# A change to a kernel

A Trainium2 kernel in raw Bass. Each change is traced through the code before it is run; then its result is given, and at the end why.

## The inputs

From the reference program:

~~~python
kernel_name = 'mk_hybrid_d2_jaxref_r8_2e1caf'
~~~

The reference program's inputs, by name, type and shape:

~~~text
L0_attn_a_x: float32 [4, 1024, 128]
L0_attn_a_q_w: float32 [128, 128]
L0_attn_a_q_b: float32 [128]
L0_attn_a_k_w: float32 [128, 128]
L0_attn_a_k_b: float32 [128]
L0_attn_a_v_w: float32 [128, 128]
L0_attn_a_v_b: float32 [128]
L0_attn_a_o_w: float32 [128, 128]
L0_attn_a_o_b: float32 [128]
L0_attn_b_gamma: float32 [128]
L0_attn_b_w_q: float32 [128, 1024]
L0_attn_b_w_kv: float32 [128, 2048]
L0_attn_b_w_out: float32 [1024, 128]
L0_attn_b_null_kv: float32 [2, 16, 1, 64]
L0_ffn_router_kernel_DE: float32 [128, 8]
L0_ffn_kernel_gating_EDF: float32 [8, 128, 256]
L0_ffn_kernel_up_EDF: float32 [8, 128, 256]
L0_ffn_kernel_down_EFD: float32 [8, 256, 128]
L1_attn_a_wq: float32 [128, 128]
L1_attn_a_bq: float32 [128]
L1_attn_a_wk: float32 [128, 128]
L1_attn_a_bk: float32 [128]
L1_attn_a_wv: float32 [128, 128]
L1_attn_a_bv: float32 [128]
L1_attn_a_wo: float32 [128, 128]
L1_attn_a_bo: float32 [128]
L1_attn_b_Wq: float32 [128, 128]
L1_attn_b_bq: float32 [128]
L1_attn_b_Wk: float32 [2, 128, 128]
L1_attn_b_bk: float32 [2, 128]
L1_attn_b_Wv: float32 [2, 128, 128]
L1_attn_b_bv: float32 [2, 128]
L1_attn_b_Wo: float32 [128, 128]
L1_attn_b_bo: float32 [128]
L1_attn_b_ln_g: float32 [128]
L1_attn_b_ln_b: float32 [128]
L1_ffn_input_ids: int32 [2, 64]
L1_ffn_gate_w: float32 [16, 128]
L1_ffn_gate_b: float32 [16]
L1_ffn_w13: float32 [16, 128, 128]
L1_ffn_w2: float32 [16, 128, 64]
L1_ffn_w13_s: float32 [128, 128]
L1_ffn_w2_s: float32 [128, 64]
~~~

## The kernel

This version passes the check below. Parts that the changes do not touch are left out, as marked.

~~~python
from contextlib import ExitStack
import concourse.bass as bass
from concourse import mybir
F32 = mybir.dt.float32
BF16 = mybir.dt.bfloat16
ALU = mybir.AluOpType
ACT = mybir.ActivationFunctionType
AX = mybir.AxisListType
P = 128
B, S, D = 4, 1024, 128
TT = S // P
HALF = 512
NH = 16
DH = D // NH
WH = 64
GH = 4
GROUPS = NH // GH
# ... lines 18 to 20 left out
BETA, THR, SPIKE_STEPS = 0.95, 1.0, 4
EPS = 1e-5
LIN_N = 512
LIN_K = 2
def hybrid_kernel(nc, A, out):
    ctx = ExitStack()
    with ctx:
        def sb(name, shape, dt=F32):
            return ctx.enter_context(nc.sbuf_tensor(name, shape, dt))
        sems = {}
        def sem(name):
            if name not in sems:
                sems[name] = ctx.enter_context(nc.semaphore(name))
            return sems[name]
        def end_stage(*names):
            nc.all_engine_barrier()
            for name in names:
                nc.sync.sem_clear(sem(name))
            nc.all_engine_barrier()
        ps = ctx.enter_context(nc.psum_tensor("ps", [P, 8, HALF], F32))
        ident = sb("ident", [P, P])
        head_mask = sb("head_mask", [P, NH])
        pair_mask = sb("pair_mask", [P, 2])
# ... lines 44 to 56 left out
        xT = sb("xT", [P, S])
        stats = sb("stats", [P, TT, 6])
        meanvar = sb("meanvar", [P, TT, 2])
# ... lines 60 to 90 stand in the diff
            per = HALF // w
            k = -(-n // per)
            return ps[:, bank:bank + k, :].rearrange("p k (t w) -> p (k t) w", w=w)[:, 0:n, :]
        def layer_norm(src, dst):
            st, mv, pw, nd, tp, ev = (sem(n) for n in ("ln_stats", "ln_meanvar", "ln_pow", "ln_rows", "ln_transposed", "ln_evacuated"))
# ... lines 96 to 110 left out
                def _(pool):
                    pool.wait_ge(mv, TT + 1)
                    pool.tensor_tensor(rstd[:, :], rstd[:, :], half_neg[:, :], ALU.pow).then_inc(pw, 1)
                @block.tensor
                def _(pe):
                    for t in range(TT):
                        pe.wait_ge(nd, t + 1)
                        pe.transpose(tiles_of(0)[:, t, :], dst[:, t, :], ident[:, :]).then_inc(tp, 1)
                @block.scalar
                def _(act):
                    for k in range(2):
                        act.wait_ge(tp, 4 * k + 4)
                        act.activation(xT[:, k * HALF:(k + 1) * HALF], ps[:, k, :], ACT.Copy).then_inc(ev, 1)
            end_stage("ln_stats", "ln_meanvar", "ln_pow", "ln_rows", "ln_transposed", "ln_evacuated")
        def rows_out(srcT, weights, bias_rows, first_bank=2):
# ... lines 126 to 143 left out
        def lif_projections():
            mm, cur, ch = sem("lp_products"), sem("lp_current"), sem("lp_chain")
            with nc.Block() as block:
# ... lines 147 to 156 left out
                def _(act):
                    for n, b in enumerate(("a_qb", "a_kb")):
                        act.wait_ge(mm, 2 * n + 2)
                        act.activation(qT[:, n, :].rearrange("p (k c) -> p k c", k=2), ps[:, 2 * n:2 * n + 2, :],
                                       ACT.Identity, bias=W[b][:, 0:1]).then_inc(cur, 1)
                @block.vector
                def _(dve):
# ... lines 164 to 169 left out
                    def neurons(c, counts):
# ... lines 171 to 176 left out
                        for step in range(2, SPIKE_STEPS + 1):
                            chained(dve.scalar_tensor_tensor(out=counts, in0=mem, scalar=THR, in1=counts,
                                                             op0=ALU.is_gt, op1=ALU.add))
                            if step < SPIKE_STEPS:
                                chained(dve.scalar_tensor_tensor(out=nxt, in0=mem, scalar=BETA, in1=c,
                                                                 op0=ALU.mult, op1=ALU.add))
# ... lines 183 to 191 stand in the diff
                    neurons(kT[:, 0, :], kT[:, 1, :])
                    chained(dve.tensor_copy(v_rows[:, :, 0:D], kT[:, 1, :].rearrange("p (t d) -> p t d", d=D)))
            end_stage("lp_products", "lp_current", "lp_chain")
# ... lines 195 to 201 left out
        def narrow_post(g):
            tp, ch = sem("np_transposed"), sem("np_chain")
            with nc.Block() as block:
                @block.tensor
                def _(pe):
                    for hh in range(GH):
                        for j in range(2):
                            pe.transpose(tiles_of(0)[:, 2 * hh + j, :], outT[:, hh, j * P:(j + 1) * P],
                                         ident[:, :]).then_inc(tp, 1)
                @block.vector
                def _(dve):
                    for hh in range(GH):
# ... lines 214 to 218 left out
                        dst = o_rows[:, :, bass.ds(g * (GH * DH) + hh * DH, DH)].rearrange("p (c j) w -> p c j w", j=2)
# ... lines 220 to 222 left out
        def lif_heads(g):
            qh, vh, sc, ex, pv, oe = (sem(n) for n in ("lh_query", "lh_value", "lh_scores", "lh_exp", "lh_sums", "lh_out"))
            scale = 1.0 / (SPIKE_STEPS * SPIKE_STEPS) / float(DH) ** 0.5
            with nc.Block() as block:
                @block.vector
                def _(dve):
                    for hh in range(GH + 1):
# ... lines 230 to 236 stand in the diff
                            dve.tensor_copy(outT[:, hh - 1, 0:256], ps[:, 6, 0:256]).then_inc(oe, 1)
                @block.gpsimd
                def _(pool):
                    for hh in range(GH):
                        if hh < 2:
                            pool.memset(v_head[:, hh, :, DH:32], 0.0).then_inc(vh, 1)
                            pool.wait_ge(vh, 3 * hh + 1)
# ... lines 244 to 273 left out
                def _(act):
                    for hh in range(GH):
                        if hh >= 2:
                            act.wait_ge(pv, hh - 1)
                        for kt in range(TT):
                            u = TT * hh + kt
                            act.wait_ge(sc, u + 1)
# ... lines 281 to 403 stand in the diff
            todo = (("c_qw", "c_qb", "c_qrw", "c_qrb", qT), ("c_kw", "c_kb", "c_krw", "c_krb", kT))
            with nc.Block() as block:
                @block.sync
                def _(sp):
                    sp.dma_start(cos_t, A["cos"]).then_inc(sem("rp_tables"), 16)
                    sp.dma_start(sin_t, A["sin"]).then_inc(sem("rp_tables"), 16)
# ... lines 410 to 422 left out
                def _(dve):
# ... lines 424 to 434 left out
                    dve.tensor_scalar(qT[:, 0, :], qT[:, 0, :], scale, None, ALU.mult).then_inc(ro, 1)
                    dve.wait_ge(mm, 8 + TT)
                    dve.tensor_tensor(v_rows[:, :, 0:D], tiles_of(4),
                                      W["c_vb"][:, :].unsqueeze(1).broadcast_to([P, TT, D]), ALU.add).then_inc(ro, 1)
                @block.gpsimd
                def _(pool):
# ... lines 441 to 467 stand in the diff
                @block.tensor
                def _(pe):
                    for c in range(n_blocks):
                        for t in range(TT):
                            pe.transpose(tiles_of(2 * c)[:, t, :], o_rows[:, t, c * P:(c + 1) * P],
                                         ident[:, :]).then_inc(tp, 1)
# ... lines 474 to 483 left out
        SHIFT = 64
        HB = 4
        RING = 4
        AHEAD = TT + 3
        q_scratch = nc.dram_tensor("q_scratch", [NH, PROD, DH, S], BF16, kind="Internal").ap()
        k_scratch = nc.dram_tensor("k_scratch", [NH, PROD, DH, S], BF16, kind="Internal").ap()
        parts = big[:, 4096:4096 + 3072].bitcast(BF16).rearrange("p (n c) -> p n c", c=S)
        rest = big[:, 7168:7168 + 1024]
# ... lines 492 to 497 stand in the diff
        eye8 = sb("eye8", [P, TT, TT])
        ident_bf = sb("ident_bf", [P, P], BF16)
# ... lines 500 to 641 left out
                def _(pool):
                    for h in range(NH - HB):
                        pool.wait_ge(sc, TT * (h + 1))
                        pool.memset(q_ops[SHIFT:SHIFT + TT, h % HB, :], 0.0).then_inc(sem("ra_cleared"), 1)
            end_stage(*names, "ra_loaded", "ra_cleared")
        def rows_of_heads():
            tp, ch = sem("np_transposed"), sem("np_chain")
            rec = row_rec_all
            with nc.Block() as block:
# ... lines 651 to 659 left out
                def _(dve):
                    for h in range(NH):
                        dve.wait_ge(tp, 4 * (h // 2) + 4)
                        part = tiles_of(0, n=16)[:, 2 * (h % 8):2 * (h % 8) + 2, :].rearrange("p j (c w) -> p c j w", w=32)
                        r = rec[:, h, :].rearrange("p (c j) -> p c j", j=2)
                        dve.reciprocal(r, part[:, :, :, DH]).then_inc(ch, 1)
                        dve.wait_ge(ch, 2 * h + 1)
                        dst = o_rows[:, :, h * DH:(h + 1) * DH].rearrange("p (c j) w -> p c j w", j=2)
                        dve.tensor_tensor(dst, part[:, :, :, 0:DH], r.unsqueeze(3).broadcast_to([P, 4, 2, DH]),
# ... lines 669 to 740 stand in the diff
                        part = ps[:, hh, :].rearrange("p (j c w) -> p c j w", j=4, c=2)
# ... lines 742 to 752 stand in the diff
            other = vals.unsqueeze(2).broadcast_to([P, TT, n_e, n_e])
            own = vals.unsqueeze(3).broadcast_to([P, TT, n_e, n_e])
# ... lines 755 to 772 left out
                def _(pe):
                    for t in range(TT):
                        last = pe.matmul(lg[:, t, :], xT[:, t * P:(t + 1) * P], W["m_router"][:, :], start=True, stop=True)
                    last.then_inc(mm, 1)
# ... lines 777 to 868 left out
                def _(pe):
                    for t in range(TT):
                        last = pe.matmul(lg[:, t, :], xT[:, t * P:(t + 1) * P], W["n_router"][:, :], start=True, stop=True)
                    last.then_inc(mm, 1)
                @block.scalar
                def _(act):
                    act.wait_ge(mm, 1)
                    act.activation(r_a[:, :, :], lg, ACT.Exp, scale=-1.0).then_inc(ex, 1)
# ... lines 877 to 977 left out
                def _(pool):
                    ws = [W["l_qw"][:, :]] + [W[w][:, k * D:(k + 1) * D] for w in ("l_kw", "l_vw") for k in range(LIN_K)]
                    for n, w in enumerate(ws):
                        pool.tensor_tensor(lin_w[:, n, :], w, ident[:, :], ALU.add).then_inc(wi, 1)
# ... lines 982 to 1034 left out
        with nc.Block() as block:
            @block.sync
            def _(sp):
# ... lines 1038 to 1045 left out
                sp.wait_ge(sem("weights_in"), 16 * (len(const) + len(resident)))
            @block.gpsimd
            def _(pool):
                pool.memset(half_neg[:, :], -0.5).then_inc(sem("half_set"), 1)
            @block.vector
            def _(dve):
# ... lines 1052 to 1057 stand in the diff
                def _(sp):
                    sp.dma_start(x[:, :, :], x_in[b]).then_inc(sem("x_in"), 16)
                    sp.wait_ge(sem("x_in"), 16)
# ... lines 1061 to 1068 left out
            layer_norm(x, xn)
            router_first()
            experts_first()
# ... lines 1072 to 1087 stand in the diff
            layer_norm(x, xn)
            rope_projections()
# ... lines 1090 to 1107 left out
                def _(sp):
                    sp.dma_start(x_out[b], x[:, :, :]).then_inc(sem("x_out"), 16)
                    sp.wait_ge(sem("x_out"), 16)
# ... lines 1111 to 1128 left out
def _layout(np, i):
# ... lines 1130 to 1137 left out
    a["a_vb"], a["a_ob"] = rows(i["L0_attn_a_v_b"]), rows(i["L0_attn_a_o_b"])
    a["m_router"] = i["L0_ffn_router_kernel_DE"]
    a["m_gate"] = i["L0_ffn_kernel_gating_EDF"].transpose(1, 0, 2).reshape(D, E0 * F0)
# ... lines 1141 to 1147 stand in the diff
    for k in "qkvo":
        a[f"c_{k}w"] = i[f"L1_attn_a_w{k}"].T
# ... lines 1150 to 1180 left out
~~~

## The check

Each version is built for the chip and then run in the instruction-level simulator with its race detector on. The run must end, and the outputs must be finite and agree with the reference within bounds. A version can fail by a data race, a semaphore race, a deadlock, NaN or inf, wrong values, a read of memory that it has not written, or a refusal by the build. The simulator fills memory that was never written with NaN and refuses most reads of bytes that still belong to an earlier tile.

## Change 1, to the kernel above

~~~diff
--- before.py
+++ after.py
@@ -60,31 +60,28 @@
         rstd = sb("rstd", [P, TT])
         qT = sb("qT", [P, 2, S])
         kT = sb("kT", [P, 2, S])
-        qc = sb("qc", [P, S], BF16)
-        kc = sb("kc", [P, S], BF16)
         v_rows = sb("v_rows", [P, TT, 256])
         q_head = sb("q_head", [P, 2, S])
         q_head_bf = sb("q_head_bf", [P, 2, S], BF16)
-        v_head = sb("v_head", [P, 2, TT, WH])
-        probs = sb("probs", [P, 2, S + 8])
-        probsT = sb("probsT", [P, 2, TT, S])
-        null_probs = sb("null_probs", [P, GH, TT])
-        neg_max = sb("neg_max", [P, GH, TT])
-        row_sum = sb("row_sum", [P, GH, TT])
+        v_head = sb("v_head", [P, 2, TT, 32])
         row_rec = sb("row_rec", [P, GH, TT])
-        outT = sb("outT", [P, GH, HALF])
-        o_rows = sb("o_rows", [P, TT, 256])
+        BIG = 24064
+        big = sb("big", [P, BIG])
+        probsT = big[:, 0:2 * TT * S].rearrange("p (a t s) -> p a t s", a=2, t=TT)
+        outT = big[:, 2 * TT * S:2 * TT * S + GH * HALF].rearrange("p (h c) -> p h c", h=GH)
+        o_rows = big[:, 20480:20480 + TT * 256].rearrange("p (t c) -> p t c", c=256)
+        counts = big[:, 22528:22528 + S].bitcast(BF16).rearrange("p (n c) -> p n c", c=S)
+        qc, kc = counts[:, 0, :], counts[:, 1, :]
         lifm, lift = q_head[:, 0, :], q_head[:, 1, :]
         o_tmp = q_head[:, :, :].rearrange("p a (t c) -> p (a t) c", c=256)
         r_s = sb("r_s", [P, TT])
         r_r = sb("r_r", [P, TT])
-        big = probsT[:, :, :, :].rearrange("p a t s -> p (a t s)")
         r_cmp = big[:, 0:TT * E1 * E1]
         r_eq = big[:, TT * E1 * E1:2 * TT * E1 * E1]
         act_g = big[:, 4096:4096 + 2 * HALF].rearrange("p (a n) -> p a n", a=2)
         fuse = big[:, 5120:5120 + 4 * HALF].rearrange("p (a n) -> p a n", a=4)
         r_a, r_b, r_c, r_w = (big[:, 10240 + k * P:10240 + (k + 1) * P].rearrange("p (t e) -> p t e", e=E1) for k in range(4))
-        cos_t, sin_t = probs[:, 0, 0:S], probs[:, 1, 0:S]
+        cos_t, sin_t = q_head[:, 0, :], q_head[:, 1, :]
         x_in = A["x"].rearrange("b (t p) d -> b p t d", p=P)
         x_out = out.rearrange("b (t p) d -> b p t d", p=P)
         def tiles_of(bank, n=TT, w=P):
@@ -183,9 +180,9 @@
                                 chained(dve.scalar_tensor_tensor(out=mem, in0=mem, scalar=THR, in1=nxt,
                                                                  op0=ALU.is_gt, op1=ALU.subtract, reverse1=True))
                     dve.wait_ge(cur, 1)
-                    neurons(qT[:, 0, :], qc[:, :])
+                    neurons(qT[:, 0, :], qc)
                     dve.wait_ge(cur, 2)
-                    neurons(qT[:, 1, :], kc[:, :])
+                    neurons(qT[:, 1, :], kc)
                     dve.wait_ge(mm, 4 + TT)
                     chained(dve.tensor_tensor(kT[:, 0, :].rearrange("p (t d) -> p t d", d=D), tiles_of(4),
                                               W["a_vb"][:, :].unsqueeze(1).broadcast_to([P, TT, D]), ALU.add))
@@ -230,7 +227,7 @@
                         if hh < GH:
                             if hh >= 2:
                                 dve.wait_ge(sc, TT * (hh - 1))
-                            dve.tensor_scalar(q_head_bf[:, hh % 2, :], qc[:, :], head_mask[:, bass.ds(g * GH + hh, 1)],
+                            dve.tensor_scalar(q_head_bf[:, hh % 2, :], qc, head_mask[:, bass.ds(g * GH + hh, 1)],
                                               None, ALU.mult).then_inc(qh, 1)
                         if hh >= 1:
                             dve.wait_ge(pv, hh)
@@ -281,123 +278,6 @@
                             act.activation(probsT[:, hh % 2, kt, :].rearrange("p (k c) -> p k c", k=2),
                                            ps[:, 2 * (u % 2):2 * (u % 2) + 2, :], ACT.Exp, scale=scale).then_inc(ex, 1)
             end_stage("lh_query", "lh_value", "lh_scores", "lh_exp", "lh_sums", "lh_out")
-        def softmax_heads(g, width, q_of, k_of, mask_of, null_of, value_head, value_sums, sums_bank, out_cols):
-            names = ("sh_query", "sh_value", "sh_scores", "sh_max", "sh_exp", "sh_transposed", "sh_evac_act",
-                     "sh_evac_dve", "sh_sums", "sh_out", "sh_null")
-            qh, vh, sc, mx, ex, tp, ea, ed, pv, oe, nu = (sem(n) for n in names)
-            wide = width > S
-            banks = 3 if wide else 2
-            units = GH * TT
-            def scores_of(u):
-                return ps[:, banks * (u % 2):banks * (u % 2) + banks, :].rearrange("p k c -> p (k c)")[:, 0:width]
-            with nc.Block() as block:
-                @block.tensor
-                def _(pe):
-                    def transposes(u):
-                        pe.wait_ge(ex, u + 1)
-                        for half in range(2):
-                            if u > 0 or half:
-                                pe.wait_ge(ed if half == 0 else ea, u if half == 0 else u + 1)
-                            for j in range(4):
-                                mm = pe.transpose(ps[:, 7, j * P:(j + 1) * P],
-                                                  probs[:, u % 2, (4 * half + j) * P:(4 * half + j + 1) * P], ident[:, :])
-                            mm.then_inc(tp, 1)
-                            if half == 0:
-                                between(u)
-                    def between(u):
-                        hh, qt = divmod(u, TT)
-                        if hh >= 1:
-                            sums(hh - 1, qt)
-                    def sums(hh, kt):
-                        if kt == 0:
-                            pe.wait_ge(vh, hh + 1)
-                            pe.wait_ge(ea, TT * (hh + 1))
-                            pe.wait_ge(ed, TT * (hh + 1))
-                            if hh >= 1:
-                                pe.wait_ge(oe, hh)
-                        mm = value_sums(pe, hh, kt)
-                        if kt == TT - 1:
-                            mm.then_inc(pv, 1)
-                    for u in range(units + 1):
-                        if u < units:
-                            hh, qt = divmod(u, TT)
-                            if qt == 0:
-                                pe.wait_ge(qh, hh + 1)
-                            if u >= 2:
-                                pe.wait_ge(ex, u - 1)
-                            for k in range(2):
-                                mm = pe.matmul(scores_of(u)[:, k * HALF:(k + 1) * HALF],
-                                               q_head[:, hh % 2, qt * P:(qt + 1) * P],
-                                               k_of(hh)[:, k * HALF:(k + 1) * HALF], start=True, stop=True)
-                            if wide:
-                                mm = pe.matmul(scores_of(u)[:, S:S + 1], q_head[:, hh % 2, qt * P:(qt + 1) * P],
-                                               null_of(hh), start=True, stop=True)
-                            mm.then_inc(sc, 1)
-                        if u >= 1:
-                            transposes(u - 1)
-                    for kt in range(TT):
-                        sums(GH - 1, kt)
-                @block.vector
-                def _(dve):
-                    def query_head(hh):
-                        if hh >= 2:
-                            dve.wait_ge(sc, TT * (hh - 1))
-                        dve.tensor_scalar(q_head[:, hh % 2, :], q_of(hh), mask_of(hh), None, ALU.mult).then_inc(qh, 1)
-                    query_head(0)
-                    query_head(1)
-                    for u in range(units + 1):
-                        hh, qt = divmod(u, TT)
-                        if u < units:
-                            dve.wait_ge(sc, u + 1)
-                            dve.tensor_reduce(neg_max[:, hh, qt:qt + 1], scores_of(u), AX.X, ALU.max,
-                                              negate=True).then_inc(mx, 1)
-                        if u >= 1:
-                            ph, pq = divmod(u - 1, TT)
-                            if pq == 0 and ph >= 2:
-                                dve.wait_ge(pv, ph - 1)
-                            dve.wait_ge(tp, 2 * u)
-                            dve.tensor_copy(probsT[:, ph % 2, 4:8, pq * P:(pq + 1) * P],
-                                            ps[:, 7, :].rearrange("p (j c) -> p j c", c=P)).then_inc(ed, 1)
-                        if qt == 0 and 1 <= hh < GH - 1:
-                            query_head(hh + 1)
-                        if hh >= 2 and qt == 0:
-                            dve.wait_ge(pv, hh - 1)
-                            dve.tensor_copy(outT[:, hh - 2, 0:out_cols], ps[:, sums_bank, 0:out_cols]).then_inc(oe, 1)
-                    for hh in range(GH - 1, GH):
-                        dve.wait_ge(pv, hh + 1)
-                        dve.tensor_copy(outT[:, hh, 0:out_cols], ps[:, sums_bank, 0:out_cols]).then_inc(oe, 1)
-                @block.scalar
-                def _(act):
-                    for u in range(units + 1):
-                        hh, qt = divmod(u, TT)
-                        if u < units:
-                            act.wait_ge(mx, u + 1)
-                            if u >= 2:
-                                act.wait_ge(tp, 2 * (u - 1))
-                                if wide:
-                                    act.wait_ge(nu, u - 1)
-                            act.activation(probs[:, u % 2, 0:width], scores_of(u), ACT.Exp,
-                                           bias=neg_max[:, hh, qt:qt + 1],
-                                           accum_out=row_sum[:, hh, qt:qt + 1]).then_inc(ex, 1)
-                        if u >= 1:
-                            ph, pq = divmod(u - 1, TT)
-                            if pq == 0 and ph >= 2:
-                                act.wait_ge(pv, ph - 1)
-                            act.wait_ge(tp, 2 * u - 1)
-                            act.activation(probsT[:, ph % 2, 0:4, pq * P:(pq + 1) * P],
-                                           ps[:, 7, :].rearrange("p (j c) -> p j c", c=P), ACT.Copy).then_inc(ea, 1)
-                @block.gpsimd
-                def _(pool):
-                    for hh in range(GH):
-                        if hh >= 2:
-                            pool.wait_ge(pv, hh - 1)
-                        value_head(pool, hh).then_inc(vh, 1)
-                        if wide:
-                            for qt in range(TT):
-                                u = TT * hh + qt
-                                pool.wait_ge(ex, u + 1)
-                                pool.tensor_copy(null_probs[:, hh, qt:qt + 1], probs[:, u % 2, S:S + 1]).then_inc(nu, 1)
-            end_stage(*names)
         def rope_projections():
             mm, ra, ro = sem("rp_products"), sem("rp_parts"), sem("rp_done")
             scale = float(DH) ** -0.5
@@ -441,27 +321,6 @@
                     for hh in range(2):
                         pool.memset(v_head[:, hh, :, DH:32], 0.0).then_inc(ro, 1)
             end_stage("rp_products", "rp_parts", "rp_done", "rp_tables")
-        def scaled_post(g):
-            tp, ch = sem("np_transposed"), sem("np_chain")
-            with nc.Block() as block:
-                @block.tensor
-                def _(pe):
-                    for hh in range(GH):
-                        for j in range(2):
-                            pe.transpose(tiles_of(0)[:, 2 * hh + j, :], outT[:, hh, j * P:(j + 1) * P],
-                                         ident[:, :]).then_inc(tp, 1)
-                @block.vector
-                def _(dve):
-                    dve.reciprocal(row_rec[:, :, :], row_sum[:, :, :]).then_inc(ch, 1)
-                    dve.wait_ge(ch, 1)
-                    for hh in range(GH):
-                        dve.wait_ge(tp, 4 * (hh // 2) + 4)
-                        part = tiles_of(0)[:, 2 * hh:2 * hh + 2, :].rearrange("p j (c w) -> p c j w", w=32)
-                        rec = row_rec[:, hh, :].rearrange("p (c j) -> p c j", j=2)
-                        dst = o_rows[:, :, bass.ds(g * (GH * DH) + hh * DH, DH)].rearrange("p (c j) w -> p c j w", j=2)
-                        dve.tensor_tensor(dst, part[:, :, :, 0:DH], rec.unsqueeze(3).broadcast_to([P, 4, 2, DH]),
-                                          ALU.mult).then_inc(ch, 1)
-            end_stage("np_transposed", "np_chain")
         def transposed_rows(n_blocks):
             tp, ev = sem("tr_transposed"), sem("tr_evacuated")
             with nc.Block() as block:
@@ -492,6 +351,12 @@
         q_ops = big[:, 8192:8192 + 2048].bitcast(BF16).rearrange("p (n c) -> p n c", c=S)
         k_ops = big[:, 10240:10240 + 2048].bitcast(BF16).rearrange("p (n c) -> p n c", c=S)
         ring = big[:, 12288:12288 + RING * S].rearrange("p (n c) -> p n c", c=S)
+        w_ops = big[:, 16384:16384 + 7680].bitcast(BF16).rearrange("p (n c) -> p n c", c=S)
+        wideT = big[:, 0:NH * HALF].rearrange("p (h c) -> p h c", c=HALF)
+        w_parts = big[:, 8192:8192 + 3072].bitcast(BF16).rearrange("p (n c) -> p n c", c=S)
+        rest2 = big[:, 11264:12288].rearrange("p (n c) -> p n c", c=HALF)
+        v_pair = v_rows[:, :, :].rearrange("p t c -> p (t c)").rearrange("p (a t c) -> p a t c", a=2, c=P)
+        key_acc, shift_rows = kT, q_head_bf
         half_max = sb("half_max", [P, 2, TT, 2])
         max_bf = sb("max_bf", [P, 2, TT], BF16)
         shift_z = sb("shift_z", [P, 2, TT, TT], BF16)
@@ -669,72 +534,313 @@
                                           ALU.mult).then_inc(ch, 1)
             end_stage("np_transposed", "np_chain")
         row_rec_all = sb("row_rec_all", [P, NH, TT])
-        bq_w = sb("bq_w", [P, 256])
-        bk_w = sb("bk_w", [P, 256])
-        bv_w = sb("bv_w", [P, 256])
-        bo_w = sb("bo_w", [P, 2, D])
-        bn_k = sb("bn_k", [P, 2])
-        bn_v = sb("bn_v", [P, 256])
-        def wide_projections(g):
-            wl, mm, ev = sem("wp_weights"), sem("wp_products"), sem("wp_done")
+        WB = 3
+        q12 = w_ops[:, 0:WB, :]
+        q13 = w_ops[:, WB:2 * WB, :]
+        k11 = w_ops[:, 2 * WB:3 * WB, :]
+        k22 = w_ops[:, 3 * WB:4 * WB, :]
+        k31 = w_ops[:, 4 * WB:5 * WB, :]
+        PLACES = ((q12, 0, 0), (q12, 1, 1), (q13, 0, 0), (q13, 1, 2),
+                  (k11, 0, 3), (k11, 1, 3), (k22, 0, 4), (k22, 1, 4), (k31, 0, 5), (k31, 1, 3))
+        pair_w = sb("pair_w", [P, 2, 3, P])
+        null_v = sb("null_v", [P, 256])
+        out_w = sb("out_w", [P, 2, D])
+        null_map = sb("null_map", [P, NH])
+        null_scores = sb("null_scores", [P, TT, NH])
+        max_all = sb("max_all", [P, NH, TT], BF16)
+        raw_max = sb("raw_max", [P, 2, TT])
+        key_sums = sb("key_sums", [P, NH, TT])
+        null_all = sb("null_all", [P, NH, TT])
+        ones_f = sb("ones_f", [P, P])
+        ones_bf = sb("ones_bf", [P, P], BF16)
+        WIDE_SCALE = float(WH) ** -0.5
+        def null_keys():
+            ld, bl, mm = sem("nk_loaded"), sem("nk_blocks"), sem("nk_products")
+            wqT = big[:, 0:NH // 2 * D].rearrange("p (a d) -> p a d", d=D)
+            nk = big[:, 1024:1024 + NH // 2]
+            blocks = big[:, 2048:2048 + NH].rearrange("p (a j) -> p a j", j=2)
             with nc.Block() as block:
                 @block.sync
                 def _(sp):
-                    sp.dma_start(bq_w[:, :], A["b_qw"][:, bass.ds(g * 256, 256)]).then_inc(wl, 16)
-                    sp.dma_start(bk_w[:, :], A["b_kvw"][:, bass.ds(g * 256, 256)]).then_inc(wl, 16)
-                    sp.dma_start(bv_w[:, :], A["b_kvw"][:, bass.ds(g * 256 + 1024, 256)]).then_inc(wl, 16)
-                    sp.dma_start(bo_w[:, :, :], A["b_ow"][:, bass.ds(g * 2, 2), :]).then_inc(wl, 16)
-                    sp.dma_start(bn_k[:, :], A["b_nk"][:, bass.ds(g * 2, 2)]).then_inc(wl, 16)
-                    sp.dma_start(bn_v[:, :], A["b_nv"][:, bass.ds(g * 256, 256)]).then_inc(wl, 16)
-                @block.tensor
-                def _(pe):
-                    pe.wait_ge(wl, 96)
-                    for c in range(2):
-                        for n, w in enumerate((bq_w, bk_w)):
-                            if c:
-                                pe.wait_ge(ev, n + 1)
+                    sp.dma_start(wqT, A["b_qwT"]).then_inc(ld, 16)
+                    sp.dma_start(nk, A["b_nk"]).then_inc(ld, 16)
+                @block.vector
+                def _(dve):
+                    dve.memset(ones_f[:, :], 1.0).then_inc(bl, 1)
+                    dve.memset(ones_bf[:, :], 1.0).then_inc(bl, 1)
+                    dve.wait_ge(ld, 32)
+                    dve.tensor_tensor(blocks, nk.unsqueeze(2).broadcast_to([P, NH // 2, 2]),
+                                      pair_mask[:, :].unsqueeze(1).broadcast_to([P, NH // 2, 2]), ALU.mult).then_inc(bl, 1)
+                    dve.wait_ge(mm, 1)
+                    dve.tensor_copy(null_map[:, :], ps[:, 0, 0:NH]).then_inc(bl, 1)
+                @block.tensor
+                def _(pe):
+                    pe.wait_ge(bl, 3)
+                    for a in range(NH // 2):
+                        mm_ = pe.matmul(ps[:, 0, 2 * a:2 * a + 2], wqT[:, a, :], blocks[:, a, :], start=True, stop=True)
+                    mm_.then_inc(mm, 1)
+            end_stage("nk_loaded", "nk_blocks", "nk_products")
+        def wide_heads():
+            names = ("wa_chunk", "wa_part1", "wa_rest", "wa_part2", "wa_part3", "wa_values", "wa_kept",
+                     "wa_loaded", "wa_null", "wa_first", "wa_max", "wa_combined", "wa_shift", "wa_turned", "wa_shifted",
+                     "wa_scores", "wa_exp", "wa_sums", "wa_out", "wa_added", "wa_key_sums", "wa_zeroed", "wa_null_kept")
+            wl = [sem("wa_weights_even"), sem("wa_weights_odd")]
+            (ck, p1, rs, p2, p3, vv, kp, ld, nl, fs, mx, cb, zs, tn, sh, sc, ex, pv, oe, ad, ks, zr, nk) = (sem(n) for n in names)
+            units = NH * TT
+            pairs = NH // 2
+            turned = ps[0:TT, 7, :].bitcast(BF16)
+            AT = {-22: 0, -21: 1, -20: 2, -18: 3, -12: 4, -10: 5}
+            START = -22
+            def chunks_at(n):
+                return [(i, c) for o, c in AT.items() for i in range(pairs) if 2 * TT * i + o == n]
+            slots = range(START, units + 3)
+            with nc.Block() as block:
+                @block.sync
+                def _(sp):
+                    def weights(i):
+                        if i >= 2:
+                            sp.wait_ge(ck, 6 * (i - 1))
+                        sp.dma_start(pair_w[:, i % 2, :, :], A["b_pw"][:, i, :, :]).then_inc(wl[i % 2], 16)
+                    weights(0)
+                    weights(1)
+                    for h in range(NH):
+                        i, j = divmod(h, 2)
+                        if h >= WB:
+                            sp.wait_ge(sc, TT * (h - WB + 1))
+                        for n, (dst, half, part) in enumerate(PLACES):
+                            done = 4 * i + (2 if part < 3 else 4)
+                            sp.wait_ge((p1, p2, p3)[part % 3], done)
+                            sp.dma_start(dst[WH * half:WH * half + WH, h % WB, :], w_parts[WH * j:WH * j + WH, part, :]).then_inc(ld, 16)
+                        sp.wait_ge(ld, 16 * len(PLACES) * (h + 1))
+                        sp.nop().then_inc(sem("wa_operands"), 1)
+                        if j == 1 and i + 2 < pairs:
+                            weights(i + 2)
+                @block.tensor
+                def _(pe):
+                    readers_of_7 = []
+                    def bank7(*readers):
+                        for signal, count in readers_of_7:
+                            pe.wait_ge(signal, count)
+                        readers_of_7[:] = readers
+                    def chunk(i, c):
+                        if c == 0:
+                            pe.wait_ge(wl[i % 2], 16 * (i // 2 + 1))
+                        if c < 4:
+                            bank7((p1, 4 * i + c + 1), (rs, 4 * i + c + 1))
+                        else:
+                            bank7((vv, 2 * i + c - 3))
+                        if c < 4:
+                            pe.matmul(ps[:, 7, :], pair_w[:, i % 2, c // 2, :], xT[:, (c % 2) * HALF:(c % 2 + 1) * HALF],
+                                      start=True, stop=True).then_inc(ck, 1)
+                        else:
+                            for t in range(4):
+                                k = 4 * (c - 4) + t
+                                mm = pe.matmul(ps[:, 7, t * P:(t + 1) * P], xT[:, k * P:(k + 1) * P], pair_w[:, i % 2, 2, :],
+                                               start=True, stop=True)
+                            mm.then_inc(ck, 1)
+                    def first_scores(m, half):
+                        h, qt = divmod(m, TT)
+                        if qt == 0 and half == 0:
+                            pe.wait_ge(sem("wa_operands"), h + 1)
+                        if m >= 1:
+                            pe.wait_ge(mx, 2 * (m - 1) + half + 1)
+                        pe.matmul(ps[:, half, :], q12[:, h % WB, qt * P:(qt + 1) * P],
+                                  k11[:, h % WB, half * HALF:(half + 1) * HALF], start=True, stop=True).then_inc(fs, 1)
+                    def turn(h):
+                        pe.wait_ge(zs, h + 1)
+                        bank7((sh, h + 1))
+                        for t in range(TT):
+                            mm = pe.transpose(turned[:, t * P:(t + 1) * P], shift_z[:, h % 2, t, :], ident_bf[:, :])
+                        mm.then_inc(tn, 1)
+                    def sums(n):
+                        h, kt = divmod(n, TT)
+                        if kt == 0:
+                            pe.wait_ge(vv, 2 * (h // 2) + 2)
+                            if h >= 1:
+                                pe.wait_ge(oe, h)
+                        pe.wait_ge(ex, n + 1)
+                        for c in range(2):
+                            mm = pe.matmul(ps[WH * c:WH * c + WH, 6, :], v_pair[:, (h // 2) % 2, kt, WH * (h % 2):WH * (h % 2) + WH],
+                                           ring[:, n % RING, HALF * c:HALF * c + HALF], start=(kt == 0), stop=(kt == TT - 1))
+                        mm.then_inc(pv, 1)
+                    def across(h):
+                        pe.wait_ge(ad, (TT - 1) * (h + 1))
+                        bank7((kp, h + 1))
+                        for t in range(TT):
+                            mm = pe.matmul(ps[:, 7, t:t + P], key_acc[:, h % 2, t * P:(t + 1) * P], ones_f[:, :], start=True, stop=True)
+                        mm.then_inc(ks, 1)
+                    bank7((nk, 1))
+                    for t in range(TT):
+                        mm = pe.matmul(tiles_of(7, w=NH)[:, t, :], xT[:, t * P:(t + 1) * P], null_map[:, :], start=True, stop=True)
+                    mm.then_inc(nl, 1)
+                    for n in slots:
+                        m = n + AHEAD
+                        for i, c in chunks_at(n):
+                            chunk(i, c)
+                        if 0 <= m < units:
+                            first_scores(m, 0)
+                        if 0 <= n < units:
+                            h, kt = divmod(n, TT)
+                            if kt == 0:
+                                pe.wait_ge(sh, h + 1)
+                            if n >= 2:
+                                pe.wait_ge(ex, n - 1)
+                            keys = [o[:, h % WB, kt * P:(kt + 1) * P] for o in (k11, k22, k31)] + [ones_bf[:, :]]
+                            queries = [o[:, h % WB, :] for o in (q12, q12, q13)] + [shift_rows[:, h % 2, :]]
                             for k in range(2):
-                                pe.matmul(ps[:, 2 * n + k, :], w[:, c * P:(c + 1) * P], xT[:, k * HALF:(k + 1) * HALF],
-                                          start=True, stop=True).then_inc(mm, 1)
-                    for t in range(TT):
-                        pe.matmul(tiles_of(4, w=256)[:, t, :], xT[:, t * P:(t + 1) * P], bv_w[:, :],
-                                  start=True, stop=True).then_inc(mm, 1)
+                                for s, (kk, qq) in enumerate(zip(keys, queries)):
+                                    mm = pe.matmul(ps[:, 2 + 2 * (n % 2) + k, :], kk, qq[:, k * HALF:(k + 1) * HALF],
+                                                   start=(s == 0), stop=(s == 3))
+                            mm.then_inc(sc, 1)
+                        if 0 <= m < units:
+                            first_scores(m, 1)
+                        if m >= TT and m % TT == 0 and m // TT <= NH:
+                            turn(m // TT - 1)
+                        if 2 <= n < units + 2:
+                            sums(n - 2)
+                        if n >= TT + 1 and n % TT == 1:
+                            across(n // TT - 1)
+                @block.vector
+                def _(dve):
+                    def chunk(i, c):
+                        if c < 4:
+                            g = 4 * i + c
+                            dve.wait_ge(ck, 6 * i + c + 1)
+                            dve.wait_ge(p1, g + 1)
+                            if g >= 2:
+                                dve.wait_ge(p3, g - 1)
+                            dve.tensor_tensor(rest2[:, g % 2, :], ps[:, 7, :], w_parts[:, 3 * (c // 2), (c % 2) * HALF:(c % 2 + 1) * HALF],
+                                              ALU.subtract).then_inc(rs, 1)
+                    dve.memset(shift_rows[:, :, :], 0.0).then_inc(zr, 1)
+                    dve.wait_ge(nl, 1)
+                    dve.tensor_copy(null_scores[:, :, :], tiles_of(7, w=NH)).then_inc(nk, 1)
+                    for n in slots:
+                        m = n + AHEAD
+                        for i, c in chunks_at(n):
+                            chunk(i, c)
+                        if 0 <= m < units:
+                            h, qt = divmod(m, TT)
+                            for half in range(2):
+                                dve.wait_ge(fs, 2 * m + half + 1)
+                                dve.tensor_reduce(half_max[:, h % 2, qt, half:half + 1], ps[:, half, :], AX.X, ALU.max).then_inc(mx, 1)
+                            if qt == TT - 1:
+                                dve.wait_ge(mx, 2 * m + 2)
+                                dve.tensor_reduce(raw_max[:, h % 2, :], half_max[:, h % 2, :, :], AX.X, ALU.max).then_inc(cb, 1)
+                                dve.wait_ge(cb, 2 * h + 1)
+                                if h == 0:
+                                    dve.wait_ge(nk, 1)
+                                dve.tensor_tensor(max_all[:, h, :], raw_max[:, h % 2, :], null_scores[:, :, h], ALU.max).then_inc(cb, 1)
+                                dve.wait_ge(cb, 2 * h + 2)
+                                if h >= 2:
+                                    dve.wait_ge(tn, h - 1)
+                                dve.scalar_tensor_tensor(out=shift_z[:, h % 2, :, :],
+                                                         in0=max_all[:, h, :].unsqueeze(1).broadcast_to([P, TT, TT]), scalar=-1.0,
+                                                         in1=eye8[:, :, :], op0=ALU.mult, op1=ALU.mult).then_inc(zs, 1)
+                        if 1 <= n <= units:
+                            h, kt = divmod(n - 1, TT)
+                            if kt >= 1:
+                                if kt == 1 and h >= 2:
+                                    dve.wait_ge(ks, h - 1)
+                                dve.wait_ge(ex, n)
+                                if kt >= 2:
+                                    dve.wait_ge(ad, (TT - 1) * h + kt - 1)
+                                first = ring[:, (n - 2) % RING, :] if kt == 1 else key_acc[:, h % 2, :]
+                                dve.tensor_tensor(key_acc[:, h % 2, :], first, ring[:, (n - 1) % RING, :], ALU.add).then_inc(ad, 1)
+                        if n >= TT + 1 and n % TT == 1:
+                            h = n // TT - 1
+                            dve.wait_ge(ks, h + 1)
+                            dve.tensor_copy(key_sums[:, h, :], ps[:, 7, 0:TT]).then_inc(kp, 1)
                 @block.scalar
                 def _(act):
-                    for c in range(2):
-                        for n, (dst, s) in enumerate(((qT, float(WH) ** -0.5), (kT, 1.0))):
-                            act.wait_ge(mm, 4 * c + 2 * n + 2)
-                            act.activation(dst[:, c, :].rearrange("p (k c) -> p k c", k=2), ps[:, 2 * n:2 * n + 2, :],
-                                           ACT.Copy, scale=s).then_inc(ev, 1)
-                @block.vector
-                def _(dve):
-                    dve.wait_ge(mm, 8 + TT)
-                    dve.tensor_copy(v_rows[:, :, :], tiles_of(4, w=256)).then_inc(ev, 1)
-            end_stage("wp_weights", "wp_products", "wp_done")
-        def wide_pv(pe, hh, kt):
-            for c in range(2):
-                mm = pe.matmul(ps[64 * c:64 * c + 64, 6, :], v_head[:, hh % 2, kt, :],
-                               probsT[:, hh % 2, kt, HALF * c:HALF * c + HALF], start=(kt == 0), stop=(kt == TT - 1))
-            return mm
+                    def shift_row(h):
+                        act.wait_ge(tn, h + 1)
+                        if h == 0:
+                            act.wait_ge(zr, 1)
+                        if h >= 2:
+                            act.wait_ge(sc, TT * (h - 1))
+                        act.activation(shift_rows[0:TT, h % 2, :], turned, ACT.Copy).then_inc(sh, 1)
+                    for n in slots:
+                        m = n + AHEAD
+                        for i, c in chunks_at(n):
+                            act.wait_ge(ck, 6 * i + c + 1)
+                            if c < 4:
+                                if c in (0, 2) and i >= 1:
+                                    act.wait_ge(sem("wa_operands"), 2 * i)
+                                act.activation(w_parts[:, 3 * (c // 2), (c % 2) * HALF:(c % 2 + 1) * HALF], ps[:, 7, :],
+                                               ACT.Copy).then_inc(p1, 1)
+                            else:
+                                if c == 4 and i >= 2:
+                                    act.wait_ge(pv, 2 * TT * (i - 1))
+                                act.activation(v_pair[:, i % 2, 4 * (c - 4):4 * (c - 4) + 4, :],
+                                               ps[:, 7, :].rearrange("p (t c) -> p t c", c=P), ACT.Copy).then_inc(vv, 1)
+                        if 0 <= n < units:
+                            h, kt = divmod(n, TT)
+                            act.wait_ge(sc, n + 1)
+                            if n >= RING:
+                                hr, kr = divmod(n - RING, TT)
+                                act.wait_ge(pv, n - RING + 1)
+                                act.wait_ge(ad, (TT - 1) * hr + max(kr, 1))
+                            act.activation(ring[:, n % RING, :].rearrange("p (k c) -> p k c", k=2),
+                                           ps[:, 2 + 2 * (n % 2):4 + 2 * (n % 2), :], ACT.Exp, scale=WIDE_SCALE).then_inc(ex, 1)
+                        if m >= TT and m % TT == 0 and m // TT <= NH:
+                            shift_row(m // TT - 1)
+                        if n % TT == 1 and n >= TT + 1:
+                            h = n // TT - 1
+                            act.wait_ge(pv, TT * (h + 1))
+                            act.activation(wideT[:, h, :], ps[:, 6, :], ACT.Copy).then_inc(oe, 1)
+                @block.gpsimd
+                def _(pool):
+                    for g in range(4 * pairs):
+                        i, c = divmod(g, 4)
+                        cols = slice((c % 2) * HALF, (c % 2 + 1) * HALF)
+                        if c in (0, 2) and i >= 1:
+                            pool.wait_ge(sem("wa_operands"), 2 * i)
+                        pool.wait_ge(rs, g + 1)
+                        pool.tensor_copy(w_parts[:, 3 * (c // 2) + 1, cols], rest2[:, g % 2, :]).then_inc(p2, 1)
+                        pool.wait_ge(p2, g + 1)
+                        pool.tensor_tensor(w_parts[:, 3 * (c // 2) + 2, cols], rest2[:, g % 2, :],
+                                           w_parts[:, 3 * (c // 2) + 1, cols], ALU.subtract).then_inc(p3, 1)
+            end_stage(*names, "wa_operands", "wa_weights_even", "wa_weights_odd")
+        def null_share():
+            ch, ex = sem("ns_chain"), sem("ns_exp")
+            with nc.Block() as block:
+                @block.vector
+                def _(dve):
+                    dve.tensor_tensor(null_all[:, :, :], null_scores[:, :, :].rearrange("p t h -> p h t"), max_all[:, :, :],
+                                      ALU.subtract).then_inc(ch, 1)
+                    dve.wait_ge(ex, 1)
+                    dve.tensor_tensor(key_sums[:, :, :], key_sums[:, :, :], null_all[:, :, :], ALU.add).then_inc(ch, 1)
+                    dve.wait_ge(ch, 2)
+                    dve.reciprocal(row_rec_all[:, :, :], key_sums[:, :, :]).then_inc(ch, 1)
+                @block.scalar
+                def _(act):
+                    act.wait_ge(ch, 1)
+                    act.activation(null_all[:, :, :], null_all[:, :, :], ACT.Exp, scale=WIDE_SCALE).then_inc(ex, 1)
+            end_stage("ns_chain", "ns_exp")
         def wide_post(g):
-            tp, ch, nn = sem("np_transposed"), sem("np_chain"), sem("wn_null")
-            with nc.Block() as block:
+            tp, ch, nn, wl = sem("np_transposed"), sem("np_chain"), sem("wn_null"), sem("wn_loaded")
+            with nc.Block() as block:
+                @block.sync
+                def _(sp):
+                    sp.dma_start(null_v[:, :], A["b_nv"][:, g * 256:(g + 1) * 256]).then_inc(wl, 16)
+                    sp.dma_start(out_w[:, :, :], A["b_ow"][:, 2 * g:2 * g + 2, :]).then_inc(wl, 16)
+                    sp.wait_ge(wl, 32)
                 @block.tensor
                 def _(pe):
                     for hh in range(GH):
                         for j in range(4):
                             pe.transpose(ps[:, hh, j * P:(j + 1) * P],
-                                         outT[:, hh, j * P:(j + 1) * P], ident[:, :]).then_inc(tp, 1)
+                                         wideT[:, GH * g + hh, j * P:(j + 1) * P], ident[:, :]).then_inc(tp, 1)
                 @block.gpsimd
                 def _(pool):
+                    pool.wait_ge(wl, 32)
                     for hh in range(GH):
                         pool.tensor_tensor(o_tmp[:, :, hh * WH:(hh + 1) * WH],
-                                           null_probs[:, hh, :].unsqueeze(2).broadcast_to([P, TT, WH]),
-                                           bn_v[:, hh * WH:(hh + 1) * WH].unsqueeze(1).broadcast_to([P, TT, WH]),
+                                           null_all[:, GH * g + hh, :].unsqueeze(2).broadcast_to([P, TT, WH]),
+                                           null_v[:, hh * WH:(hh + 1) * WH].unsqueeze(1).broadcast_to([P, TT, WH]),
                                            ALU.mult).then_inc(nn, 1)
                 @block.vector
                 def _(dve):
-                    dve.reciprocal(row_rec[:, :, :], row_sum[:, :, :]).then_inc(ch, 1)
                     for hh in range(GH):
                         dve.wait_ge(tp, 4 * hh + 4)
                         dve.wait_ge(nn, hh + 1)
@@ -742,11 +848,11 @@
                         tmp = o_tmp[:, :, hh * WH:(hh + 1) * WH]
                         t4 = tmp.rearrange("p (c j) w -> p c j w", c=2)
                         dve.tensor_tensor(t4, part, t4, ALU.add).then_inc(ch, 1)
-                        dve.wait_ge(ch, 2 * hh + 2)
+                        dve.wait_ge(ch, 2 * hh + 1)
                         dve.tensor_tensor(o_rows[:, :, hh * WH:(hh + 1) * WH], tmp,
-                                          row_rec[:, hh, :].unsqueeze(2).broadcast_to([P, TT, WH]),
+                                          row_rec_all[:, GH * g + hh, :].unsqueeze(2).broadcast_to([P, TT, WH]),
                                           ALU.mult).then_inc(ch, 1)
-            end_stage("np_transposed", "np_chain", "wn_null")
+            end_stage("np_transposed", "np_chain", "wn_null", "wn_loaded")
         def ranks(dve, ch, n0, vals, n_e, top):
             cmp4 = r_cmp[:, 0:TT * n_e * n_e].rearrange("p (t e f) -> p t e f", t=TT, e=n_e)
             eq4 = r_eq[:, 0:TT * n_e * n_e].rearrange("p (t e f) -> p t e f", t=TT, e=n_e)
@@ -1052,6 +1158,7 @@
                 dve.wait_ge(sem("weights_in"), 16 * (N_CONST + len(resident)))
                 dve.tensor_copy(ident_bf[:, :], ident[:, :]).then_inc(sem("half_set"), 1)
         end_stage("weights_in", "half_set")
+        null_keys()
         with nc.Fori(0, B) as b:
             with nc.Block() as block:
                 @block.sync
@@ -1072,16 +1179,12 @@
             layer_norm(x, xn)
             layer_norm(xn, xn)
             affine_xT(W["b_gamma"][:, 0:1], None)
-            with nc.Fori(0, GROUPS) as g:
-                wide_projections(g)
-                softmax_heads(
-                    g, S + 1, lambda hh: qT[:, hh // 2, :], lambda hh: kT[:, hh // 2, :],
-                    lambda hh: pair_mask[:, hh % 2:hh % 2 + 1], lambda hh: bn_k[:, hh // 2:hh // 2 + 1],
-                    lambda eng, hh: eng.tensor_copy(v_head[:, hh % 2, :, :], v_rows[:, :, hh * WH:(hh + 1) * WH]),
-                    wide_pv, 6, HALF)
+            wide_heads()
+            null_share()
+            for g in range(GROUPS):
                 wide_post(g)
                 transposed_rows(2)
-                rows_out([qT[:, 0, :], qT[:, 1, :]], [bo_w[:, 0, :], bo_w[:, 1, :]], None)
+                rows_out([qT[:, 0, :], qT[:, 1, :]], [out_w[:, 0, :], out_w[:, 1, :]], None)
             layer_norm(x, xn)
             router_first()
             experts_first()
@@ -1141,7 +1244,9 @@
     a["m_up"] = i["L0_ffn_kernel_up_EDF"].transpose(1, 0, 2).reshape(D, E0 * F0)
     a["m_down"] = i["L0_ffn_kernel_down_EFD"].reshape(E0 * F0 // P, P, D).transpose(1, 0, 2)
     a["b_gamma"] = col(i["L0_attn_b_gamma"])
-    a["b_qw"], a["b_kvw"] = i["L0_attn_b_w_q"], i["L0_attn_b_w_kv"]
+    a["b_qwT"] = i["L0_attn_b_w_q"].T.reshape(NH // 2, P, D).transpose(1, 0, 2)
+    wkv = i["L0_attn_b_w_kv"]
+    a["b_pw"] = np.stack([w.reshape(D, NH // 2, P) for w in (i["L0_attn_b_w_q"], wkv[:, :NH * WH], wkv[:, NH * WH:])], 2)
     a["b_ow"] = i["L0_attn_b_w_out"].reshape(NH // 2, P, D).transpose(1, 0, 2)
     a["b_nk"] = i["L0_attn_b_null_kv"][0].reshape(NH // 2, P).T
     a["b_nv"] = rows(i["L0_attn_b_null_kv"][1].reshape(-1))
~~~

### Trace

1. Hunks in order.
 - Allocations: `qc`, `kc`, `probsT`, `outT`, `o_rows` become views of `big` (24064 fp32). `v_head` narrows to 32. `probs`, `row_sum`, `neg_max`, `null_probs` go. `cos_t`, `sin_t` move to `q_head`.
 - `neurons` and the query copy take `qc`, `kc` as APs.
 - `softmax_heads` and `scaled_post` go.
 - New views: `w_ops`, `wideT`, `w_parts`, `rest2`, `v_pair`, `key_acc` (on `kT`), `shift_rows` (on `q_head_bf`).
 - `wide_projections` and `wide_pv` go; `null_keys`, `wide_heads`, `null_share` come; `wide_post` uses `wideT`, `null_all`, `row_rec_all`.
 - The main body calls them; `_layout` adds `b_qwT`, `b_pw`.

2. Views of `big`. `wideT` 0–8192, `w_parts` 8192–11264, `rest2` 11264–12288, `ring` 12288–16384, `w_ops` 16384–24064 (15 × 1024 bf16). All disjoint and ending at BIG. The overlays `outT` 16384–18432, `o_rows` 20480–22528 and `counts` 22528–23552 overlap `w_ops`, but belong to other stages, fenced by `end_stage`. In the narrow stage `probsT` ends at 16384, so `o_rows` and `qc` survive across groups. `wideT` survives all four `wide_post` calls, since `o_rows` is apart. Closed.

3. Space: removed 101,832 bytes per partition; added 96,256 for `big` plus 7,808 for small tensors, 104,064 in all. Growth is 2,232 bytes; the total cannot be formed.

4. Could `cos_t` on `q_head` clash inside `rope_projections`? The arithmetic at lines 424–434 is left out. The destinations `qT`, `kT` each have two halves and the final scale reads `qT[:, 0, :]`. Nothing else printed writes `q_head` in that stage. `lifm` and `o_tmp` belong to other stages.

5. `null_keys`. `bl` is raised by VectorE only, in order; count 3 follows `wait_ge(ld, 32)`, so PE sees `wqT` and `blocks`. lhsT is [128 pair rows, D], rhs [128, 2], output [D, 2]: `null_map[d, h]`. `ones_f`, `ones_bf` are written here, before the barrier.

6. Operands. q12 = [q1;q2], q13 = [q1;q3], k11, k22, k31 = [k3;k1]. The three products give q1k1+q2k1+q1k2+q2k2+q1k3+q3k1, a near-fp32 score. The fourth term, `ones_bf` with `shift_rows`, subtracts the bf16 maximum. `null_share` subtracts the same `max_all`, so the shift cancels, and both exponentials use `WIDE_SCALE`.

7. Bank 7. Slots modulo 8: `across` 1, chunks 2, 3, 4, 6 then 4, 6, `turn` 5; no slot has two. Each `bank7` waits for the previous user's readers: chunk 0..3 for `p1` and `rs`, chunk 4/5 for `vv` 2i+1 and 2i+2, `turn` for `sh`, `across` for `kp`. Do ScalarE and VectorE read the bank at once in a chunk? `dve.wait_ge(p1, g + 1)` orders them. The Trainium skill's PSUM page makes any two engines on one bank and quadrant an error, so this line matters; it closes.

8. Banks 0/1: `mx` 2(m-1)+half+1 guards each overwrite, and `fs` 2m+half+1 matches the issue order. Banks 2–5: `ex >= n-1` means unit n-2 was evacuated. Bank 6: `oe >= h` before the first sum; head h is evacuated at slot 8h+9 and the next head's sums begin at 8h+10. The two halves of bank 6 start at partitions 0 and 64, separate quadrants, so one `start` does not clear the other's bits, as the PSUM page states for zero regions.

9. First trips. Slots run −22..130, m = n+11. Pair 0 chunks 0..3 run at −22, −21, −20, −18. SP loads head 0 after `p1`, `p2`, `p3` reach 2 and 4, waits `ld` 160, raises `wa_operands`. PE needs 1 at slot −11. Head 1 is loaded before SP blocks in `weights(2)` on `ck >= 6`, reached at slot −10. No cycle.

10. Middle trip. Head 5 (i=2) loads over head 2's slot after `sc >= 24`, reached at slot 23; it is needed at slot 29. ScalarE's chunk (3,0) at slot 26 waits `wa_operands >= 6`, after those loads. The general bound: head 2i−1 needs `sc` 16i−24, which precedes slot 16i−22. GpSimd has the same wait. `rest2` is guarded by `p3 >= g-1`.

11. Ring. Before unit n writes, `pv >= n-3` and `ad >= 7*hr+max(kr,1)`. For n=4: unit 0 was read by the kt=1 addition, `ad` 1. For n=5: kr=1, also 1. For n=12: unit 8, `ad` 8. The additions run on VectorE at slots up to n−2, so no cycle. `key_acc` reuse waits `ks >= h-1`, and the in-place chain waits on `ad`.

12. `across` writes columns t..t+127 repeatedly. Column t is last written by tile t, since tile t+1 starts at t+1. So `ps[:, 7, 0:8]` holds the eight sums. Correct.

13. Shift path. VectorE makes `zs` h+1 at slot 8h−4; `turn(h)` is at 8h−3, `shift_row(h)` too, scores of h at 8h. `shift_z` reuse waits `tn >= h-1`, `shift_rows` reuse `sc >= 8(h-1)`. The zeros come from the memset, ordered by `zr`, so rows 8..127 are not NaN. `eye8` exists already; its fill is in lines left out, so whether it is before this stage is not shown.

14. Values: `v_pair` pair i≥2 waits `pv >= 16(i-1)`, and sums wait `vv` 2(h//2)+2. Last trips: `turn(15)` at 117, `across(15)` and the last evacuation at 129, both in range.

15. Weights: even and odd semaphores each have one DMA in flight, because `ck >= 6(i-1)` implies the earlier one landed. This meets the DMA page's one-semaphore-per-slot warning. `ld` is waited at its full total, so no partial count can satisfy it. The 23 names match the 23 unpacked variables, and all are cleared with the three extra ones.

16. `null_share`: `ch` 1, `ex`, `ch` 2, reciprocal; ordered. `wide_post`: removing the reciprocal shifts the chain wait to 2hh+1, which matches two increments per head. GpSimd waits `wl` 32; `nn` covers `o_tmp`. `out_w` is read after the barrier. GpSimd touches only SBUF throughout.

17. Weighing: no fault follows from the printed lines. The riskiest access is the ring overwrite with two readers, closed by the `pv` and `ad` waits; the left-out users of `q_head` and `eye8` are the remaining doubt. The forecast is a pass.

Verdict before the run: it passes the check (chance of passing: 77 in 100).

### Result

The version passed the check.

## Why change 1 passed

A near version failed with a semaphore race:

~~~text
SemaphoreRace: PE (I-2703) waits for semaphore $137 wa_weights >= 16, which can be met by SP (I-2313) (incremented it to 16) and also by SP (I-2314) (incremented it to 32): on hardware the wait may pass after either.
~~~

From that version to this one:

~~~diff
--- before.py
+++ after.py
@@ -582,8 +582,9 @@
             end_stage("nk_loaded", "nk_blocks", "nk_products")
         def wide_heads():
-            names = ("wa_weights", "wa_chunk", "wa_part1", "wa_rest", "wa_part2", "wa_part3", "wa_values", "wa_kept",
+            names = ("wa_chunk", "wa_part1", "wa_rest", "wa_part2", "wa_part3", "wa_values", "wa_kept",
                      "wa_loaded", "wa_null", "wa_first", "wa_max", "wa_combined", "wa_shift", "wa_turned", "wa_shifted",
                      "wa_scores", "wa_exp", "wa_sums", "wa_out", "wa_added", "wa_key_sums", "wa_zeroed", "wa_null_kept")
-            (wl, ck, p1, rs, p2, p3, vv, kp, ld, nl, fs, mx, cb, zs, tn, sh, sc, ex, pv, oe, ad, ks, zr, nk) = (sem(n) for n in names)
+            wl = [sem("wa_weights_even"), sem("wa_weights_odd")]
+            (ck, p1, rs, p2, p3, vv, kp, ld, nl, fs, mx, cb, zs, tn, sh, sc, ex, pv, oe, ad, ks, zr, nk) = (sem(n) for n in names)
             units = NH * TT
             pairs = NH // 2
@@ -600,5 +601,5 @@
                         if i >= 2:
                             sp.wait_ge(ck, 6 * (i - 1))
-                        sp.dma_start(pair_w[:, i % 2, :, :], A["b_pw"][:, i, :, :]).then_inc(wl, 16)
+                        sp.dma_start(pair_w[:, i % 2, :, :], A["b_pw"][:, i, :, :]).then_inc(wl[i % 2], 16)
                     weights(0)
                     weights(1)
@@ -624,5 +625,5 @@
                     def chunk(i, c):
                         if c == 0:
-                            pe.wait_ge(wl, 16 * (i + 1))
+                            pe.wait_ge(wl[i % 2], 16 * (i // 2 + 1))
                         if c < 4:
                             bank7((p1, 4 * i + c + 1), (rs, 4 * i + c + 1))
@@ -800,5 +801,5 @@
                         pool.tensor_tensor(w_parts[:, 3 * (c // 2) + 2, cols], rest2[:, g % 2, :],
                                            w_parts[:, 3 * (c // 2) + 1, cols], ALU.subtract).then_inc(p3, 1)
-            end_stage(*names, "wa_operands")
+            end_stage(*names, "wa_operands", "wa_weights_even", "wa_weights_odd")
         def null_share():
             ch, ex = sem("ns_chain"), sem("ns_exp")
~~~

The easiest place to break was the pair-weight load. `weights(0)` and `weights(1)` are issued back to back on SP with no wait between them, so two DMAs are in flight. In the near version both raised the single `wa_weights`, and PE's `pe.wait_ge(wl, 16 * (i + 1))` for i=0 asked for 16. The message says that wait can be met by SP I-2313 or by SP I-2314; these are likely the loads of pairs 0 and 1. On a chip PE could then read `pair_w[:, 0]` before it has fully landed.

The passing version has `wl = [sem("wa_weights_even"), sem("wa_weights_odd")]`, increments `wl[i % 2]` and waits `16 * (i // 2 + 1)`. Each semaphore has one load in flight: pair 2 is issued only after `ck` reaches 6, which PE reaches after passing its wait on pair 0's load. The same holds for pair 3 with `ck` 12.

The rule comes from the message, and the Trainium skill's DMA page agrees: two DMAs in flight on one semaphore can fill each other's count, so it gives each in-flight slot its own. `ld` does share one semaphore across ten DMAs, but its wait asks for the full total of all issued.

The trace in hindsight. The forecast was right. Step 15 decided it: one load in flight per weight semaphore, and `ld` waited at its full total; the near run confirms that hazard.

Step 7's residues modulo 8 are right, but with 4 and 6 listed twice they do not by themselves show that no slot has two. From -22, -21, -20, -18, -12, -10 the residues are 2, 3, 4, 6, 4, 6, but pairs repeat every 16 slots, so modulo 16 they are 10, 11, 12, 14, 4, 6; no slot holds two, as the step concluded.

Step 3's 2,232 bytes recounts. Steps 4 and 13 rested on left-out lines, for `q_head` users and the `eye8` fill; the pass settles both for the simulator.

To carry over. When a change prefetches into two buffers with DMAs, check that each increment of a semaphore that a wait does not count is ordered after that wait or after the increments that it counts.
